# A change to a kernel

A Trainium2 kernel in raw Bass. Each change is traced through the code before it is run; then its result is given, and at the end why.

## The inputs

The reference program's inputs, by name, type and shape:

~~~text
x: float32 [4, 64, 128, 128]
L0_conv_w_qkv: float32 [128, 64]
L0_conv_gamma1: float32 [128]
L0_conv_beta1: float32 [128]
L0_conv_pos_relative: float32 [16, 255]
L0_conv_gate_qr: float32 [1]
L0_conv_gate_kr: float32 [1]
L0_conv_gate_v_pos: float32 [1]
L0_conv_gate_v: float32 [1]
L0_conv_gamma_att: float32 [24]
L0_conv_beta_att: float32 [24]
L0_conv_gamma_v: float32 [16]
L0_conv_beta_v: float32 [16]
L1_conv_weight: float32 [64, 64, 3, 3]
L1_conv_pg_weight: float32 [27, 64, 3, 3]
L1_conv_pg_bias: float32 [27]
L2_conv_weight_loc: float32 [64, 64, 3, 3]
L2_conv_weight_L: float32 [64, 64, 9, 9]
L2_conv_bias_loc: float32 [64]
L2_conv_bias_ro: float32 [64]
L2_conv_eps_w: float32 [64, 64, 9]
L2_conv_eps_b: float32 [64]
L3_conv_W1: float32 [64, 64]
L3_conv_b1: float32 [64]
L3_conv_W2: float32 [576, 64]
L3_conv_b2: float32 [576]
L3_conv_alpha: float32 []
~~~

## The kernel

This version passes the check below. Parts that the changes do not touch are left out, as marked.

~~~python
import concourse.bass as bass
from concourse import mybir
from contextlib import ExitStack
import numpy as np
F32 = mybir.dt.float32
BF16 = mybir.dt.bfloat16
I32 = mybir.dt.int32
ALU = mybir.AluOpType
ACT = mybir.ActivationFunctionType
AX = mybir.AxisListType
B, C, H, W = 4, 64, 128, 128
HW = H * W
HALF = H // 2
HEADS, QK, VD = 8, 4, 8
O2 = 128
KK = 9
STEPS = 5
NSEQ = 8
# ... lines 19 to 23 left out
V_GV, V_BV, V_PGB, V_BLOC, V_BRO, V_EPSB, V_B1, V_B2, V_ALPHA, V_W, V_EPS, NVEC = 12, 14, 16, 17, 18, 19, 20, 21, 30, 31, 32, 33
class Steps:
    def __init__(self, eng, sem, start=0):
        self.eng, self.sem, self.start, self.n = eng, sem, start, 0
# ... lines 28 to 35 left out
class Env:
    def __init__(self, nc, ctx):
        self.nc, self.ctx, self.count, self.of_layer = nc, ctx, 0, []
    def sem(self, name):
        self.count += 1
        self.of_layer.append(self.nc.alloc_semaphore(f"{name}_{self.count}"))
        return self.of_layer[-1]
# ... lines 43 to 49 left out
    def sb(self, name, shape, dt=F32):
        return self.ctx.enter_context(self.nc.sbuf_tensor(name, shape, dt))
def load_constants(env, const_dram):
    nc = env.nc
    loaded = env.loaded = env.ctx.enter_context(nc.semaphore("const_loaded"))
    env.loads = 16 * len(const_dram)
# ... lines 56 to 61 left out
def image_stats(env, x):
    nc = env.nc
    here, stated, link = env.sem("half_loaded0"), env.sem("half_stated"), env.sem("stats_chain")
# ... lines 65 to 90 left out
def group_norm(env, layer):
    nc = env.nc
    moments, summed, var_ready, rooted, link = (env.sem(n) for n in ("gn_moments", "gn_summed", "gn_var", "gn_root", "gn_chain"))
    with (
        nc.sbuf_tensor(f"gn_t{layer}", [128, 4, B], F32) as t,
        nc.psum_tensor(f"gn_p{layer}", [128, 2 * B], F32) as ps,
# ... lines 97 to 123 left out
def qkv_stats(env, x):
    nc = env.nc
    N = 2048
# ... lines 127 to 129 left out
    normed, projected, rectified, stated, link, rooted = (
        env.sem(n) for n in ("x_normed", "qkv_projected", "qkv_rectified", "qkv_stated", "qkv_chain", "qkv_root"))
    kept = env.sem("stats_kept")
    with (
# ... lines 134 to 138 left out
        nc.psum_tensor("qs_p", [128, 2, N], F32) as ps,
# ... lines 140 to 200 left out
def attention_stats(env, x, posrev, v_dram):
# ... lines 202 to 206 left out
        env.sem(n) for n in ("pos_loaded", "pos_grams", "pos_kept", "bc_made", "bc_kept", "ones_set"))
    staged, projected, evacuated, affine, grammed, used, v_scaled, v_stored, link, plink = (
        env.sem(n) for n in ("group_staged", "group_projected", "group_evacuated", "qk_affine", "grammed", "grams_used",
                             "v_affine", "v_stored", "grams_chain", "v_chain"))
    v_ready = env.sem("v_evacuated")
    v_stored1 = env.sem("v_stored1")
    with ExitStack() as m:
# ... lines 214 to 225 left out
        py = m.enter_context(nc.psum_tensor("as_py", [128, 2, 512], F32))
# ... lines 227 to 271 left out
        def _(act):
            act.wait_ge(ones_set, 4)
            with act.Fori(0, B) as b:
                if True:
                    with act.Fori(0, PER) as i:
                        for s in range(2):
                            u = (b * PER + i) * 2 + s
                            act.wait_ge(grammed, (b * PER + i) * 4)
                            for k in range(2):
                                act.wait_ge(projected, (b * PER + i) * 4 + 2 * s + k + 1)
                                src = py[:, k, :].rearrange("p (n f) -> p n f", n=4)
                                dst = yt[:, s, k, :, :].rearrange("p n (q f) -> p n q f", q=2)[:, :, :, 0:32]
# ... lines 284 to 391 left out
def attention_scales(env):
    nc = env.nc
    summed, var_ready, rooted, const_ready, const_made, link = (
        env.sem(n) for n in ("mom_summed", "att_var", "att_root", "att_const", "att_const_bc", "att_chain"))
# ... lines 396 to 445 left out
def split_qk(env, x, y1, y2):
    nc = env.nc
    N = 8 * H
    PER = W // 16
    img = [env.sem("image_loaded0"), env.sem("image_loaded1")]
    staged, projected, rectified, scaled, high, rest, middle, low = (
        env.sem(n) for n in ("sp_staged", "sp_projected", "sp_rectified", "sp_scaled", "sp_high", "sp_rest", "sp_middle", "sp_low"))
    stored = [env.sem("parts_stored0"), env.sem("parts_stored1")]
    with ExitStack() as m:
# ... lines 455 to 487 left out
        def _(dve):
            with dve.Fori(0, 2) as bb:
                for par in range(2):
                    b = bb * 2 + par
                    with dve.Fori(0, PER) as i:
# ... lines 493 to 507 left out
                        for s in range(2):
                            dve.wait_ge(scaled, 4 * v + 2 * s + 2)
# ... lines 510 to 524 left out
        def _(act):
            with act.Fori(0, B * PER) as v:
                for s in range(2):
                    act.wait_ge(projected, 2 * v + s + 1)
                    act.wait_ge(scaled, 4 * v)
                    nc.scalar.activation(z[:, s, :], ps[0:64, s, :], ACT.Relu).then_inc(rectified, 1)
                for s in range(2):
                    act.wait_ge(scaled, 4 * v + 2 * s + 2)
                    act.wait_ge(stored[s], 48 * v)
# ... lines 534 to 544 left out
def attention(env, posrev, y1, y2, v_dram, av_d, den_d, vp_d):
    nc = env.nc
    N = NSEQ * H
# ... lines 548 to 550 left out
    stored = [env.sem("block_stored0"), env.sem("block_stored1")]
# ... lines 552 to 557 left out
    GROUPS = ((0, 3), (24, 2), (40, 1))
    with ExitStack() as m:
# ... lines 560 to 577 left out
        rows = lambda y, t0, nt, r0, c: y[t0:t0 + nt, r0:r0 + c * HEADS, :]
        @block.sync
        def _(sp):
# ... lines 581 to 587 left out
            def load(k, s):
                px = bass.ds(k * N, N)
                for g, (r0, nt) in enumerate(GROUPS):
                    sp.dma_start(a[r0:r0 + 8 * nt, s, :, :],
                                 y2[0:nt, :, px].rearrange("t (r h) f -> (t r) h f", h=HEADS)).then_inc(arrived[s], 16)
                    q0 = 64 + r0 // 2
                    sp.dma_start(a[q0:q0 + 4 * nt, s, :, :],
                                 y1[0, 0:nt, :, px].rearrange("t (r h) f -> (t r) h f", h=HEADS)).then_inc(arrived[s], 16)
                    for e in range(nt):
                        sp.dma_start(kb[q0 + 4 * e:q0 + 4 * e + 4, s, :, :],
                                     y1[1, g, :, px].rearrange("(r h) f -> r h f", h=HEADS)).then_inc(arrived[s], 16)
# ... lines 599 to 603 left out
            def store(k, s):
                sp.wait_ge(av_out, 4 * k + 4)
                sp.wait_ge(vp_out, 4 * k + 4)
                for j in range(4):
                    src = o1[32 * j:32 * j + 9, s, :, :]
                    every4 = lambda d: d.rearrange("r (a f) p -> r a f p", f=4)[:, :, j, :]
                    sp.dma_start(every4(av_d[bass.ds(k, 1)].rearrange("o c h n p -> (o c) (h n) p")), src[0:8]
                                 ).then_inc(stored[s], 16)
                    sp.dma_start(every4(den_d[bass.ds(k, 1)].rearrange("o h n p -> o (h n) p")), src[8:9]
                                 ).then_inc(stored[s], 16)
                    sp.dma_start(vp_d[bass.ds(k, 1)].rearrange("o c h n p -> (o c) (h n) p")[:, :, 32 * j:32 * j + 32],
                                 o2[32 * j:32 * j + 8, s, :, :]).then_inc(stored[s], 16)
# ... lines 616 to 630 left out
            for s in range(2):
                sp.wait_ge(stored[s], 16 * STORES * NBLK // 2)
# ... lines 633 to 815 left out
        def _(act):
# ... lines 817 to 831 left out
            def av_to_sbuf(k, s, q):
                act.wait_ge(av_done, 4 * k + q + 1)
                if q == 0 and not (isinstance(k, int) and k < 2):
                    act.wait_ge(stored[s], stores(k, s))
# ... lines 836 to 839 left out
            def vp_to_sbuf(k, s, f):
                act.wait_ge(vp_done, 4 * k + f + 1)
                if f == 0 and not (isinstance(k, int) and k < 2):
                    act.wait_ge(stored[s], stores(k, s))
# ... lines 844 to 876 left out
def normalise_attention(env, av_d, den_d, vp_d, zav_d, zvp_d):
    nc = env.nc
    N = 2 * NSEQ * H
    PER = 4
    loaded = [env.sem("nz_loaded0"), env.sem("nz_loaded1")]
    stored = [env.sem("nz_stored0"), env.sem("nz_stored1")]
    den_in, turned, den_out = env.sem("sums_loaded"), env.sem("sums_inverted"), env.sem("sums_stored")
    av_ready, vp_ready, stated, kept, link = (
        env.sem(n) for n in ("nz_av", "nz_vp", "nz_stated", "nz_kept", "nz_chain"))
    summed, var_ready, rooted = env.sem("z_summed"), env.sem("z_var"), env.sem("z_root")
    with ExitStack() as m:
        sb = lambda n, s, d=F32: m.enter_context(nc.sbuf_tensor(n, s, d))
        av, vp, den = sb("nz_av", [128, 2, N]), sb("nz_vp", [128, 2, N]), sb("nz_den", [128, 2, N])
        inv = sb("nz_inv", [128, B, NSEQ * H])
# ... lines 891 to 895 left out
        def load(eng, b, i, s):
            for half in range(2):
                for e in range(2):
                    k = b * 16 + half * 8 + i * 2 + e
                    dst = lambda d: d[64 * half:64 * half + 64, s, e * 1024:e * 1024 + 1024]
                    src = lambda d: d[bass.ds(k, 1)].rearrange("o c h n p -> (o h) c (n p)")
                    eng.dma_start(dst(av), src(av_d)).then_inc(loaded[s], 16)
                    eng.dma_start(dst(vp), src(vp_d)).then_inc(loaded[s], 16)
                    eng.dma_start(dst(den), den_d[bass.ds(k, 1)].rearrange("o h n p -> (o h) (n p)")
                                  .rearrange("h (c f) -> h c f", c=1).broadcast_to([HEADS, VD, NSEQ * H])).then_inc(loaded[s], 16)
        @block.sync
        def _(sp):
            blocks = den_d.rearrange("(b k) h n p -> (k h) b (n p)", b=B)
            sp.dma_start(inv[:, :, :], blocks).then_inc(den_in, 16)
            sp.wait_ge(turned, 1)
            sp.dma_start(blocks, inv[:, :, :]).then_inc(den_out, 16)
            sp.wait_ge(den_out, 16)
            with sp.Fori(0, B) as b, sp.Fori(0, PER // 2) as i:
                v = b * (PER // 2) + i
                for s in range(2):
                    sp.wait_ge(stored[s], 32 * v)
                    load(sp, b, i * 2 + s, s)
        @block.scalar
        def _(act):
            with act.Fori(0, B) as b, act.Fori(0, PER // 2) as i:
                v = b * (PER // 2) + i
                for s in range(2):
                    w = bass.ds((i * 2 + s) * 16, 16)
                    for z, d, ready in ((av, zav_d, av_ready), (vp, zvp_d, vp_ready)):
                        act.wait_ge(ready, 2 * v + s + 1)
                        act.wait_ge(stated, (2 * v + s + 1) * 8)
                        act.dma_start(d.rearrange("b s r w p -> b (s r) w p")[bass.ds(b, 1), :, w, :].rearrange("o r w p -> (o r) (w p)"),
                                      z[:, s, :]).then_inc(stored[s], 16)
            for s in range(2):
                act.wait_ge(stored[s], 32 * B * PER // 2)
# ... lines 931 to 939 left out
        def _(dve):
            dve.wait_ge(den_in, 16)
            nc.vector.reciprocal(inv[:, :, :], inv[:, :, :]).then_inc(turned, 1)
# ... lines 943 to 980 left out
        def _(pe):
            pe.wait_ge(link, 4)
            nc.tensor.matmul(ps[:, 0:4], env.vavg[:, :], t[:, 0:2, :].rearrange("p a b -> p (a b)"),
                             start=True, stop=True).then_inc(summed, 1)
def add_attention(env, x, zav_d, zvp_d, x1):
# ... lines 986 to 988 left out
    stored = [env.sem("aa_stored0"), env.sem("aa_stored1")]
    scaled, mixed, summed, stated, aggregated, kept = (
        env.sem(n) for n in ("aa_scaled", "aa_mixed", "aa_summed", "aa_stated", "aa_aggr", "aa_kept"))
    with ExitStack() as m:
# ... lines 993 to 998 left out
        def _(sp):
            def load(b, s):
                for z, d in ((za, zav_d), (zp, zvp_d)):
                    sp.dma_start(z[:, s, :, :], d.rearrange("b s r w p -> b (s r) w p")[bass.ds(b, 1), :, :, P * s:P * s + P]
                                 .rearrange("o r w p -> (o r) w p")).then_inc(loaded[s], 16)
                for half in range(2):
                    sp.dma_start(xs[64 * half:64 * half + 64, s, :, :],
                                 x[bass.ds(b, 1), :, P * s:P * s + P, 64 * half:64 * half + 64].rearrange("o c h w -> (o c) h w")
                                 ).then_inc(loaded[s], 16)
# ... lines 1008 to 1014 left out
        def _(act):
            with act.Fori(0, B) as b:
                for s in range(2):
                    act.wait_ge(loaded[s], (b + 1) * 64)
                    nc.scalar.activation(zp[:, s, :, :], zp[:, s, :, :], ACT.Identity, scale=env.zc[:, 1:2], bias=env.zc[:, 2:3]
                                         ).then_inc(scaled, 1)
                for s in range(2):
                    act.wait_ge(summed, 2 * b + s + 1)
                    for half in range(2):
                        act.dma_start(x1[bass.ds(b, 1), :, P * s:P * s + P, 64 * half:64 * half + 64].rearrange("o c h w -> (o c) h w"),
                                      xo[64 * half:64 * half + 64, s, :, :]).then_inc(stored[s], 16)
            for s in range(2):
                act.wait_ge(stored[s], 32 * B)
        @block.vector
        def _(dve):
            with dve.Fori(0, B) as b:
                for s in range(2):
                    dve.wait_ge(scaled, 2 * b + s + 1)
# ... lines 1033 to 1035 left out
                    dve.wait_ge(stored[s], 32 * b)
# ... lines 1037 to 1050 left out
def load_padded(sp, xp, x, b, sem, read=None):
    img = x[bass.ds(b, 1)].rearrange("o c h w -> (o c) h w")
    sp.dma_start(xp[0:64, 1:H + 1, 1:W + 1], img).then_inc(sem, 16)
    sp.dma_start(xp[64:128, 0:H, 1:W + 1], img).then_inc(sem, 16)
# ... lines 1055 to 1063 left out
    for p0, p1, r0, r1 in ((0, 128, 1, H), (0, 64, H, H + 1), (64, 128, 0, 1)):
# ... lines 1065 to 1071 left out
def deformable(env, x1, pgw, dcw, table, x2):
    nc = env.nc
    G = H // 4
    x_in, wl, cleared, link, normed = (env.sem(n) for n in ("xp_loaded", "dcw_loaded", "borders_cleared", "dc_chain", "xp_normed"))
    xt_done, xt_out, t_stored, z_stored = (env.sem(n) for n in ("xt_done", "xt_out", "table_stored", "table_zeroed"))
    conv_done, conv_out, prt_done, mask_out, idx_ready = (
        env.sem(n) for n in ("offsets_done", "offsets_out", "offsets_turned", "mask_out", "indices_ready"))
# ... lines 1079 to 1081 left out
    st_out, o_done, o_out = (env.sem(n) for n in ("samples_out", "group_done", "group_out"))
    raw_in = [env.sem("raw_loaded0"), env.sem("raw_loaded1")]
# ... lines 1084 to 1086 left out
    with ExitStack() as m:
# ... lines 1088 to 1113 left out
        def pairs(eng, b, params, consume, begin=lambda b: None):
# ... lines 1115 to 1126 left out
        def _(sp):
# ... lines 1128 to 1138 left out
            def begin(b):
                if b:
                    sp.wait_ge(conv_done, b * G)
                sp.dma_start(xp[0:64, 1:H + 1, 1:W + 1], x1[b]).then_inc(x_in, 16)
                sp.dma_start(xp[64:128, 0:H, 1:W + 1], x1[b]).then_inc(x_in, 16)
# ... lines 1144 to 1150 left out
            for b in range(B):
                load_raw = lambda g, s: sp.dma_start(
                    raw[:, s, :], x1.rearrange("b c h w -> b c (h w)")[bass.ds(b, 1), :, bass.ds(g * 512, 512)]
                    .rearrange("o c f -> (o c) f")).then_inc(raw_in[s], 16)
                def params(g, s):
                    load_raw(g, s)
                def consume(g, s):
                    sp.wait_ge(o_out, b * G + g + 1)
# ... lines 1159 to 1182 left out
        def _(act):
# ... lines 1184 to 1192 left out
            for b in range(B):
                def params(g, s):
# ... lines 1195 to 1197 left out
                    nc.scalar.activation(off[0:32, :], pc[:, :], ACT.Identity, bias=env.vecs[0:32, V_PGB:V_PGB + 1]).then_inc(conv_out, 1)
# ... lines 1199 to 1209 left out
        def _(pe):
            pe.wait_ge(wl, 32)
            def begin(b):
                pe.wait_ge(normed, b + 1)
# ... lines 1214 to 1224 left out
            for b in range(B):
# ... lines 1226 to 1235 left out
                def consume(g, s):
# ... lines 1237 to 1245 left out
                    pe.wait_ge(o_out, n)
# ... lines 1247 to 1252 left out
        def _(dve):
# ... lines 1254 to 1270 left out
            def begin(b):
# ... lines 1272 to 1275 left out
                nc.vector.tensor_scalar(base[:, :, :, :], base0[:, :, :, :], 1.0, None, ALU.mult).then_inc(normed, 1)
                dve.wait_ge(normed, b + 1)
                assert c.n == PROLOGUE
            begin(0)
            for b in range(B):
# ... lines 1281 to 1308 left out
                def consume(g, s):
# ... lines 1310 to 1328 left out
                    dve.wait_ge(raw_in[s], (n - s) * 8 + 16)
                    dve.wait_ge(out_st[s], (n - s) * 8)
                    nc.vector.tensor_tensor(xo[:, s, :], po[:, :], raw[:, s, :], ALU.add).then_inc(o_out, 1)
                    dve.wait_ge(o_out, n + 1)
# ... lines 1333 to 1347 left out
def bayes_weights(env, ins, wst, bias):
    nc = env.nc
    loaded, e_ready, e_done, l_done, link = (env.sem(n) for n in ("bw_loaded", "bw_abs", "bw_exp", "bw_ln", "bw_chain"))
    with (
# ... lines 1352 to 1354 left out
        nc.sbuf_tensor("bw_low", [128, KK, KK], F32) as low,
# ... lines 1356 to 1359 left out
    ):
        N = C * KK
        @block.sync
        def _(sp):
            for dst, src in ((L[:, :, :, :], ins["l2_L"]), (loc[:, :, :], ins["l2_loc"]), (eps[:, :, :], ins["l2_eps"]),
                             (low[:, :, :], ins["lower"])):
                sp.dma_start(dst, src).then_inc(loaded, 16)
        @block.scalar
        def _(act):
            act.wait_ge(e_ready, 1)
            nc.scalar.activation(e[:, :], e[:, :], ACT.Exp, scale=-1.0).then_inc(e_done, 1)
# ... lines 1371 to 1405 left out
def convolution(env, ins, x2, x3):
# ... lines 1407 to 1409 left out
    normed, link, conv_done, o_out, stated, kept = (
        env.sem(n) for n in ("cv_x_normed", "cv_chain", "cv_done", "cv_out", "x3_stated", "x3_kept"))
    cleared = env.sem("cv_cleared")
    raw_in = [env.sem("cv_raw_loaded0"), env.sem("cv_raw_loaded1")]
    out_st = [env.sem("x3_stored0"), env.sem("x3_stored1")]
    with ExitStack() as m:
# ... lines 1416 to 1426 left out
        def ahead(eng, load, store):
            load(0, 0)
            with eng.Fori(0, G // 2 - 1) as i:
                load(2 * i + 1, 1)
                store(2 * i, 0)
                load(2 * i + 2, 0)
                store(2 * i + 1, 1)
            load(G - 1, 1)
            store(G - 2, 0)
            store(G - 1, 1)
        @block.sync
        def _(sp):
            def load_image(b):
                sp.wait_ge(cleared, 1)
                sp.dma_start(padded[b % 2][0:64, 1:H + 1, 1:W + 1], x2[b]).then_inc(x_in[b % 2], 16)
                sp.dma_start(padded[b % 2][64:128, 0:H, 1:W + 1], x2[b]).then_inc(x_in[b % 2], 16)
            load_image(0)
            for b in range(B):
# ... lines 1445 to 1448 left out
                def load(g, s):
                    sp.dma_start(raw[:, s, :], flat(x2, b, g)).then_inc(raw_in[s], 16)
                def store(g, s):
                    sp.wait_ge(o_out, b * G + g + 1)
                    sp.dma_start(flat(x3, b, g), xo[:, s, :]).then_inc(out_st[s], 16)
                ahead(sp, load, store)
# ... lines 1455 to 1457 left out
        def _(act):
            act.wait_ge(cleared, 1)
            for b in range(B):
                act.wait_ge(x_in[b % 2], 32 * (b // 2) + 32)
                for p0, p1, r0, r1 in ((0, 128, 1, H), (0, 64, H, H + 1), (64, 128, 0, 1)):
                    v = padded[b % 2][p0:p1, r0:r1, 1:W + 1]
                    nc.scalar.activation(v, v, ACT.Identity, scale=env.gsc[p0:p1, b:b + 1], bias=env.gsh[p0:p1, b:b + 1]
                                         ).then_inc(normed, 1)
        @block.tensor
        def _(pe):
            for b in range(B):
                with pe.Fori(0, G // 2) as i:
                    pe.wait_ge(normed, 3 * b + 3)
                    for s in range(2):
                        pe.wait_ge(o_out, b * G + 2 * i)
                        convolve(nc, po[:, s, :], wst, padded[b % 2], 8 * i + 4 * s).then_inc(conv_done, 1)
        @block.vector
        def _(dve):
            c = Steps(dve, link)
# ... lines 1477 to 1480 left out
            with dve.Fori(0, B) as b:
                with dve.Fori(0, G // 2) as i:
                    for s in range(2):
                        n = b * G + 2 * i + s
                        dve.wait_ge(conv_done, n + 1)
                        dve.wait_ge(raw_in[s], (n - s) * 8 + 16)
                        dve.wait_ge(out_st[s], (n - s) * 8)
                        nc.vector.scalar_tensor_tensor(out=xo[:, s, :], in0=po[:, s, :], scalar=bias[0:64, 0:1], in1=raw[:, s, :],
                                                       op0=ALU.add, op1=ALU.add).then_inc(o_out, 1)
                        dve.wait_ge(kept, n)
                        dve.wait_ge(o_out, n + 1)
                        nc.vector.bn_stats(now[:, s, :], xo[:, s, :]).then_inc(stated, 1)
                        dve.wait_ge(stated, n + 1)
                        nc.vector.tensor_scalar(st[:, :, :].rearrange("p b f -> p (b f)")[:, bass.ds(n * 6, 6)], now[:, s, :],
                                                1.0, None, ALU.mult).then_inc(kept, 1)
            dve.wait_ge(kept, B * G)
            full_moments(env, c, st)
def dynamic_filters(env, ins, x3, out):
# ... lines 1499 to 1505 stand in the diff
    ROWS = CH * R
    UPDATED = (STEPS - 1) * GR
    x_in = [env.sem(f"df_x_loaded{g}") for g in range(GR)]
    copied = [env.sem(f"df_rows_copied{g}") for g in range(GR)]
    w_in, normed, link, raw_in, stored = (env.sem(n) for n in (
        "df_w_loaded", "df_normed", "df_chain", "df_raw_loaded", "df_stored"))
    hidden, active, tapped, product, squared, nadded, sadded = (env.sem(n) for n in (
        "hidden_done", "gelu_done", "tap_done", "product_done", "square_done", "squares_added", "singles_added"))
    ysummed, nsummed, yjoined, njoined = (env.sem(n) for n in (
        "products_summed", "squares_summed", "y_joined", "n_joined"))
    rooted, logged, seeded, checked, scaled, refined, moved, stepout, o_out = (env.sem(n) for n in (
        "norm_done", "norm_logged", "inverse_seeded", "seed_checked", "chunk_scaled", "chunk_refined", "rows_moved",
        "last_step_added", "df_out"))
    negated = env.sem("alpha_negated")
    with ExitStack() as m:
        sb = lambda n, s, d=F32: m.enter_context(nc.sbuf_tensor(n, s, d))
        h = sb("df_h", [128, H + 2, PW])
        w1, wp, ws = sb("df_w1", [128, 128]), sb("df_wp", [128, 3, 128]), sb("df_ws", [128, 3, 128])
        pair = sb("df_pair", [128, 64])
        t = sb("df_t", [128, 2, N])
        inv, alpha = sb("df_inv", [128, CH, N]), sb("df_alpha", [128, 1])
        pr, sq = sb("df_pr", [128, RING, N]), sb("df_sq", [128, RING, N])
        yr, nr = sb("df_y", [128, 2, CH, N]), sb("df_n", [128, 2, CH, N])
        ro, yo = sb("df_raw", [128, CH, N]), sb("df_o", [128, CH, N])
        p1 = m.enter_context(nc.psum_tensor("df_p1", [128, N], F32))
        py = m.enter_context(nc.psum_tensor("df_py", [128, N], F32))
        pn = m.enter_context(nc.psum_tensor("df_pn", [128, N], F32))
        pk = m.enter_context(nc.psum_tensor("df_pk", [128, BANKS, N], F32))
        block = m.enter_context(nc.Block())
        rows = lambda n: n.rearrange("p (r w) -> p r w", w=W)
        top = lambda n: GROUPS[n // CH][2] * ROWS + n % CH * R
        centre = lambda n: h[:, top(n) + 1:top(n) + 1 + R:2, 1:W + 1]
        alternate = lambda x, b, g, s: x[b].rearrange("c (r two) w -> c r two w", two=2)[:, g * ROWS // 2:(g + 1) * ROWS // 2, s, :]
        def shifted(n, k):
            y = top(n) + (k % 2 if k < 6 else 2)
            kx = k // 2 if k < 6 else k - 6
# ... lines 1542 to 1557 stand in the diff
                sp.dma_start(h[64:128, y:y + ROWS:2, 1:W + 1], h[0:64, y + 1:y + 1 + ROWS:2, 1:W + 1]).then_inc(copied[g], 16)
            sp.wait_ge(link, 3)
            for g in range(GR):
                load(0, g)
# ... lines 1562 to 1593 stand in the diff
                    pe.wait_ge(normed, b * GR + g + 1)
                nc.tensor.matmul(p1[:, :], w1[:, :], centre(n), start=True, stop=True).then_inc(hidden, 1)
            def tap(n, k):
                j = KK * n + k
                if k == 0:
                    pe.wait_ge(active, n + 1)
                if j >= BANKS:
                    pe.wait_ge(squared, j - BANKS + 1)
                if k < 6:
                    p = slice(64 * (k % 2), 64 * (k % 2) + 64)
                    nc.tensor.matmul(pk[:, j % BANKS, :], wp[p, k // 2, :], t[p, n % 2, :], start=True, stop=True,
                                     tile_position=(64 * (k % 2), 0)).then_inc(tapped, 1)
                else:
                    nc.tensor.matmul(pk[:, j % BANKS, :], ws[:, k - 6, :], t[:, n % 2, :], start=True, stop=True).then_inc(tapped, 1)
            def sums(n):
                pe.wait_ge(product, KK * n + KK)
                if n:
                    pe.wait_ge(yjoined, n)
                for k in range(6):
                    s = k % 2
                    nc.tensor.matmul(py[64 * s:64 * s + 64, :], pair[:, :], pr[:, (KK * n + k) % RING, :], start=(k < 2), stop=False,
                                     tile_position=(0, 64 * s))
                for s in range(2):
                    last = nc.tensor.matmul(py[64 * s:64 * s + 64, :], env.ident[:, 64 * s:64 * s + 64],
                                            pr[:, (KK * n + 8) % RING, :], start=False, stop=True, tile_position=(0, 64 * s))
# ... lines 1619 to 1622 left out
                for s in range(2):
                    last = nc.tensor.matmul(pn[64 * s:64 * s + 64, :], pair[:, :], sq[:, (KK * n + s) % RING, :], start=True, stop=True,
                                            tile_position=(0, 64 * s))
                last.then_inc(nsummed, 1)
            pe.wait_ge(w_in, 64)
            hid(0)
            for n in range(NC):
# ... lines 1630 to 1633 left out
                if n + 1 < NC:
# ... lines 1635 to 1637 left out
            sums(NC - 1)
        @block.scalar
        def _(act):
            for dst, src in ((w1[:, :], ins["l3_w1"]), (wp[:, :, :], ins["l3_wp"]), (ws[:, :, :], ins["l3_ws"]), (pair[:, :], ins["pair"])):
                act.dma_start(dst, src).then_inc(w_in, 16)
            def norm(b, g):
                act.wait_ge(x_in[g], 32 * (b + 1))
                v = h[:, g * ROWS + 1:(g + 1) * ROWS + 1:2, 1:W + 1]
                nc.scalar.activation(v, v, ACT.Identity, scale=env.gsc[:, b:b + 1], bias=env.gsh[:, b:b + 1]).then_inc(normed, 1)
            def gelu(n):
# ... lines 1648 to 1650 left out
                nc.scalar.activation(t[:, n % 2, :], p1[:, :], ACT.Gelu, bias=env.vecs[:, V_B1:V_B1 + 1]).then_inc(active, 1)
            def square(n, k):
# ... lines 1653 to 1655 left out
                if k == 6 and n:
                    act.wait_ge(nsummed, n)
                act.wait_ge(product, j + 1)
                bias = V_B2 + (k // 2 if k < 6 else k - 3)
                nc.scalar.activation(sq[:, j % RING, :], pk[:, j % BANKS, :], ACT.Square, bias=env.vecs[:, bias:bias + 1]
                                     ).then_inc(squared, 1)
            def root(q, i):
                act.wait_ge(njoined, CH * q + 2 * i + 2)
                n = nr[:, q % 2, 2 * i:2 * i + 2, :]
                nc.scalar.activation(n, n, ACT.Sqrt).then_inc(rooted, 1)
# ... lines 1666 to 1673 stand in the diff
                act.wait_ge(logged, 2 * q + i + 1)
                n = inv[:, 2 * i:2 * i + 2, :]
                nc.scalar.activation(n, n, ACT.Exp, scale=-1.0).then_inc(seeded, 1)
            act.wait_ge(env.loaded, env.loads)
            for g in range(GR):
                norm(0, g)
            gelu(0)
            for n in range(NC):
                q, c = n // CH, n % CH
                for k in range(KK):
                    square(n, k)
                    if k == 5 and n + 1 < NC:
# ... lines 1686 to 1692 left out
                    if q >= 2 and (c, k) == (3, 2):
                        b, step, g = GROUPS[q - 2]
                        if step == STEPS - 1 and b + 1 < B:
                            norm(b + 1, g)
            for stage in (root, log, seed):
                for i in range(2):
                    stage(Q - 1, i)
        @block.gpsimd
        def _(pool):
            def add(n, into, other, earlier=0):
                pool.wait_ge(squared, KK * n + other + 1)
                if earlier:
                    pool.wait_ge(nadded, 6 * n + earlier)
                a = sq[:, (KK * n + into) % RING, :]
                nc.gpsimd.tensor_tensor(a, a, sq[:, (KK * n + other) % RING, :], ALU.add).then_inc(nadded, 1)
            def singles(n):
# ... lines 1709 to 1738 stand in the diff
            nc.vector.memset(h[0:64, 0:1, 1:W + 1], 0.0).then_inc(link, 1)
            nc.vector.memset(h[64:128, H:H + 1, 1:W + 1], 0.0).then_inc(link, 1)
            dve.wait_ge(link, 3)
            def join(n):
                q, c = n // CH, n % CH
                dve.wait_ge(ysummed, n + 1)
                dve.wait_ge(sadded, n + 1)
                nc.vector.tensor_tensor(yr[:, q % 2, c, :], py[:, :], pr[:, (KK * n + 6) % RING, :], ALU.add).then_inc(yjoined, 1)
# ... lines 1747 to 1785 stand in the diff
            for n in range(NC):
                q, c = n // CH, n % CH
                b, step, g = GROUPS[q]
                for k in range(KK):
                    j = KK * n + k
                    if k == 0:
                        dve.wait_ge(copied[g], 32 * (b * STEPS + step + 1))
                        if c == 0 and g:
                            dve.wait_ge(copied[g - 1], 32 * (b * STEPS + step + 1))
                    if k == 6 and c == CH - 1 and g + 1 < GR:
                        dve.wait_ge(copied[g + 1], 32 * (b * STEPS + step + 1))
                    dve.wait_ge(tapped, j + 1)
                    bias = V_B2 + (k // 2 if k < 6 else k - 3)
# ... lines 1799 to 1823 stand in the diff
        env.vecs = env.sb("vecs", [128, NVEC])
        env.mv = env.sb("mv", [128, B, 2])
        env.gsc = env.sb("gsc", [128, B])
        env.gsh = env.sb("gsh", [128, B])
        env.gavg = env.sb("gavg", [128, 128])
        env.ident = env.sb("ident", [128, 128])
        env.headsum = env.sb("headsum", [128, 128])
        env.same_head = env.sb("same_head", [128, 33])
        env.wqkv = env.sb("wqkv", [64, O2])
        env.s1 = env.sb("s1", [128, 1])
        env.t1 = env.sb("t1", [128, 1])
        env.tmp = env.sb("tmp", [128, 16])
        env.mom = env.sb("mom", [128, 3, 2])
        env.hconst = env.sb("hconst", [128, HEADS])
        env.alpha = env.sb("alpha", [64, 2])
        env.ab = env.sb("ab", [64, 4])
        env.vavg = env.sb("vavg", [128, 128])
        env.zc = env.sb("zc", [128, 3])
        env.coef = env.sb("coef", [128, 3])
        load_constants(env, [(env.vecs[:, :], ins["vecs"]), (env.gavg[:, :], ins["gavg"]), (env.ident[:, :], ins["ident"]),
# ... lines 1844 to 1849 left out
        v_dram = nc.dram_tensor("v_t", (B, W // 4, H, 4 * HEADS * 9), F32, kind="Internal").ap()
# ... lines 1851 to 1858 left out
        zav_d = nc.dram_tensor("zav_d", (B, 2, 64, W // 2, H), F32, kind="Internal").ap()
        zvp_d = nc.dram_tensor("zvp_d", (B, 2, 64, W // 2, H), F32, kind="Internal").ap()
        x1 = nc.dram_tensor("x1", (B, C, H, W), F32, kind="Internal").ap()
# ... lines 1862 to 1866 left out
        x2 = nc.dram_tensor("x2", (B, C, H, W), F32, kind="Internal").ap()
# ... lines 1868 to 1870 left out
        x3 = nc.dram_tensor("x3", (B, C, H, W), F32, kind="Internal").ap()
        convolution(env, ins, x2, x3)
        group_norm(env, 3)
        dynamic_filters(env, ins, x3, out)
def layout(i):
# ... lines 1876 to 1879 left out
    vecs = np.zeros((128, NVEC), np.float32)
    vecs[:, V_GAMMA1] = f["L0_conv_gamma1"][order]
    vecs[:, V_BETA1] = f["L0_conv_beta1"][order]
    heads = np.arange(128) % 8
    chead = np.arange(128) % 64 // 8
    for j in range(3):
        vecs[:, V_GATT + j] = f["L0_conv_gamma_att"][8 * j + heads]
        vecs[:, V_BATT + j] = f["L0_conv_beta_att"][8 * j + heads]
    for j in range(2):
        vecs[:, V_GV + j] = f["L0_conv_gamma_v"][8 * j + chead]
        vecs[:, V_BV + j] = f["L0_conv_beta_v"][8 * j + chead]
    for v, n in ((V_GATEQ, "gate_qr"), (V_GATEK, "gate_kr"), (V_GATEV, "gate_v"), (V_GATEVP, "gate_v_pos")):
        vecs[:, v] = f["L0_conv_" + n][0]
# ... lines 1893 to 1955 left out
~~~

## The check

Each version is built for the chip and then run in the instruction-level simulator with its race detector on. The run must end, and the outputs must be finite and agree with the reference within bounds. A version can fail by a data race, a semaphore race, a deadlock, NaN or inf, wrong values, a read of memory that it has not written, or a refusal by the build. The simulator fills memory that was never written with NaN and refuses most reads of bytes that still belong to an earlier tile.

## Change 1, to the kernel above

~~~diff
--- before.py
+++ after.py
@@ -1499,7 +1499,7 @@
     nc = env.nc
     CH, GR, R = 4, 4, 8
     N = R // 2 * W
-    BANKS, RING = 5, 15
+    BANKS, RING, LAG = 5, 15, 6
     GROUPS = [(b, step, g) for b in range(B) for step in range(STEPS) for g in range(GR)]
     Q = len(GROUPS)
     NC = Q * CH
@@ -1542,16 +1542,28 @@
             return h[:, y:y + R:2, kx:kx + W]
         def updates(b, step, g):
             return b * UPDATED + (step - 1) * GR + g + 1
+        def wait_update(eng, n):
+            b, step, g = GROUPS[n // CH]
+            if step < STEPS - 1:
+                eng.wait_ge(moved, CH * updates(b, step + 1, g) - CH + n % CH + 1)
+            else:
+                eng.wait_ge(stepout, CH * (b * GR + g) + n % CH + 1)
         @block.sync
         def _(sp):
             def load(b, g):
                 for s in range(2):
                     sp.dma_start(h[64 * s:64 * s + 64, g * ROWS + 1:(g + 1) * ROWS + 1:2, 1:W + 1], alternate(x3, b, g, s)
                                  ).then_inc(x_in[g], 16)
-            def load_raw(b, g):
-                for s in range(2):
-                    sp.dma_start(ro[64 * s:64 * s + 64, :, :].rearrange("p c (r w) -> p (c r) w", w=W), alternate(x3, b, g, s)
-                                 ).then_inc(raw_in, 16)
+            def piece(x, o):
+                b, g, i = o // (CH * GR), o // CH % GR, o % CH
+                return [(alternate(x, b, g, s)[:, R // 2 * i:R // 2 * i + R // 2, :], slice(64 * s, 64 * s + 64)) for s in range(2)]
+            def load_raw(o):
+                for src, p in piece(x3, o):
+                    sp.dma_start(rows(ro[p, o % CH, :]), src).then_inc(raw_in, 16)
+            def store(o):
+                sp.wait_ge(o_out, o + 1)
+                for dst, p in piece(out, o):
+                    sp.dma_start(dst, rows(yo[p, o % CH, :])).then_inc(stored, 16)
             def copy(g):
                 y = g * ROWS
                 sp.dma_start(h[0:64, y + 2:y + 2 + ROWS:2, 1:W + 1], h[64:128, y + 1:y + 1 + ROWS:2, 1:W + 1]).then_inc(copied[g], 16)
@@ -1562,32 +1574,36 @@
             for g in range(GR):
                 sp.wait_ge(normed, g + 1)
                 copy(g)
+            for o in range(CH):
+                load_raw(o)
             for b, step, g in GROUPS:
-                if step == STEPS - 2 and g == 0:
-                    load_raw(b, 0)
                 if step < STEPS - 1:
                     sp.wait_ge(moved, CH * updates(b, step + 1, g))
                     copy(g)
-                else:
+                    continue
+                for i in range(CH):
+                    o = CH * (b * GR + g) + i
+                    store(o)
+                    if o + CH < CH * B * GR:
+                        load_raw(o + CH)
+                    if i == 1 and g and b + 1 < B:
+                        sp.wait_ge(normed, (b + 1) * GR + g)
+                        copy(g - 1)
+                if b + 1 < B:
                     sp.wait_ge(stepout, CH * (b * GR + g + 1))
-                    if b + 1 < B:
-                        load(b + 1, g)
-                    sp.wait_ge(o_out, CH * (b * GR + g + 1))
-                    for s in range(2):
-                        sp.dma_start(alternate(out, b, g, s), yo[64 * s:64 * s + 64, :, :].rearrange("p c (r w) -> p (c r) w", w=W)
-                                     ).then_inc(stored, 16)
-                    if g + 1 < GR:
-                        load_raw(b, g + 1)
-                    if b + 1 < B:
-                        sp.wait_ge(normed, (b + 1) * GR + g + 1)
+                    load(b + 1, g)
+                    if g == GR - 1:
+                        sp.wait_ge(normed, (b + 2) * GR)
                         copy(g)
-            sp.wait_ge(stored, 32 * B * GR)
+            sp.wait_ge(stored, 32 * CH * B * GR)
         @block.tensor
         def _(pe):
             def hid(n):
                 b, step, g = GROUPS[n // CH]
                 if n:
                     pe.wait_ge(active, n)
+                if n >= LAG + 1:
+                    wait_update(pe, n - LAG - 1)
                 if step:
                     pe.wait_ge(moved, CH * updates(b, step, g))
                 else:
@@ -1666,8 +1682,8 @@
             def log(q, i):
                 act.wait_ge(rooted, 2 * q + i + 1)
                 if q:
+                    act.wait_ge(checked, CH * (q - 1) + 2 * i + 2)
                     act.wait_ge(scaled, CH * (q - 1) + 2 * i + 2)
-                    act.wait_ge(checked, CH * (q - 1) + 2 * i + 2)
                 nc.scalar.activation(inv[:, 2 * i:2 * i + 2, :], nr[:, q % 2, 2 * i:2 * i + 2, :], ACT.Ln,
                                      bias=env.vecs[:, V_EPS:V_EPS + 1]).then_inc(logged, 1)
             def seed(q, i):
@@ -1709,30 +1725,24 @@
                 pool.wait_ge(product, KK * n + 8)
                 a = pr[:, (KK * n + 6) % RING, :]
                 nc.gpsimd.tensor_tensor(a, a, pr[:, (KK * n + 7) % RING, :], ALU.add).then_inc(sadded, 1)
-            def scale(q, i):
+            def scale(n):
+                q, i = n // CH, n % CH
                 pool.wait_ge(seeded, 2 * q + i // 2 + 1)
-                pool.wait_ge(yjoined, CH * q + i + 1)
+                pool.wait_ge(yjoined, n + 1)
                 y = yr[:, q % 2, i, :]
                 nc.gpsimd.tensor_tensor(y, y, inv[:, i, :], ALU.mult).then_inc(scaled, 1)
             for n in range(NC):
-                q, c = n // CH, n % CH
                 add(n, 0, 2)
                 add(n, 1, 3)
-                if q and c == 2:
-                    scale(q - 1, 1)
                 add(n, 0, 4, 1)
                 add(n, 1, 5, 2)
-                if q and c == 2:
-                    scale(q - 1, 2)
+                if n >= LAG - 1:
+                    scale(n - LAG + 1)
                 singles(n)
                 add(n, 6, 7)
-                if q and c == 2:
-                    scale(q - 1, 3)
                 add(n, 6, 8, 5)
-                if q and c == 1:
-                    scale(q - 1, 0)
-            for i in range(CH):
-                scale(Q - 1, i)
+            for n in range(NC - LAG + 1, NC):
+                scale(n)
         @block.vector
         def _(dve):
             nc.vector.memset(h[:, :, 0:PW:PW - 1], 0.0).then_inc(link, 1)
@@ -1747,39 +1757,38 @@
                 dve.wait_ge(nsummed, n + 1)
                 dve.wait_ge(nadded, 6 * n + 6)
                 nc.vector.tensor_tensor(nr[:, q % 2, c, :], pn[:, :], sq[:, (KK * n + 6) % RING, :], ALU.add).then_inc(njoined, 1)
-            def check(q, i):
-                n = nr[:, q % 2, i, :]
+            def check(n):
+                q, i = n // CH, n % CH
                 dve.wait_ge(seeded, 2 * q + i // 2 + 1)
-                nc.vector.scalar_tensor_tensor(out=n, in0=n, scalar=env.vecs[:, V_EPS:V_EPS + 1], in1=inv[:, i, :],
+                dve.wait_ge(active, min(n + LAG + 1, NC))
+                if n:
+                    wait_update(dve, n - 1)
+                nc.vector.scalar_tensor_tensor(out=p1[:, :], in0=nr[:, q % 2, i, :], scalar=env.vecs[:, V_EPS:V_EPS + 1], in1=inv[:, i, :],
                                                op0=ALU.add, op1=ALU.mult).then_inc(checked, 1)
-            def refine(q, i):
-                y = yr[:, q % 2, i, :]
-                dve.wait_ge(checked, CH * q + i + 1)
-                dve.wait_ge(scaled, CH * q + i + 1)
-                nc.vector.scalar_tensor_tensor(out=y, in0=nr[:, q % 2, i, :], scalar=-2.0, in1=y, op0=ALU.add, op1=ALU.mult
-                                               ).then_inc(refined, 1)
-            def update(q, i):
-                b, step, g = GROUPS[q]
-                n = CH * q + i
+            def refine(n):
+                dve.wait_ge(checked, n + 1)
+                dve.wait_ge(scaled, n + 1)
+                nc.vector.scalar_tensor_tensor(out=p1[:, :], in0=p1[:, :], scalar=-2.0, in1=yr[:, n // CH % 2, n % CH, :],
+                                               op0=ALU.add, op1=ALU.mult).then_inc(refined, 1)
+            def update(n):
+                b, step, g = GROUPS[n // CH]
                 dve.wait_ge(refined, n + 1)
-                y = rows(yr[:, q % 2, i, :])
                 if step < STEPS - 1:
-                    nc.vector.scalar_tensor_tensor(out=centre(n), in0=y, scalar=alpha[:, 0:1], in1=centre(n), op0=ALU.mult, op1=ALU.add
-                                                   ).then_inc(moved, 1)
+                    nc.vector.scalar_tensor_tensor(out=centre(n), in0=rows(p1[:, :]), scalar=alpha[:, 0:1], in1=centre(n),
+                                                   op0=ALU.mult, op1=ALU.add).then_inc(moved, 1)
                 else:
-                    o = CH * (b * GR + g) + i
+                    o = CH * (b * GR + g) + n % CH
                     if o >= CH:
-                        dve.wait_ge(stored, 32 * (o // CH))
-                    nc.vector.scalar_tensor_tensor(out=rows(yo[:, i, :]), in0=y, scalar=alpha[:, 0:1], in1=centre(n), op0=ALU.mult, op1=ALU.add
-                                                   ).then_inc(stepout, 1)
-            def residual(q, i):
-                b, step, g = GROUPS[q]
-                o = CH * (b * GR + g) + i
-                dve.wait_ge(raw_in, 32 * (o // CH + 1))
-                dve.wait_ge(stepout, o + 1)
-                nc.vector.tensor_tensor(yo[:, i, :], yo[:, i, :], ro[:, i, :], ALU.add).then_inc(o_out, 1)
-            CHECK = {(1, 6): 0, (1, 8): 1, (2, 1): 2, (2, 3): 3}
-            REFINE = {(2, 5): 0, (2, 7): 1, (3, 1): 2, (3, 3): 3}
+                        dve.wait_ge(stored, 32 * (o - CH + 1))
+                    nc.vector.scalar_tensor_tensor(out=rows(yo[:, o % CH, :]), in0=rows(p1[:, :]), scalar=alpha[:, 0:1], in1=centre(n),
+                                                   op0=ALU.mult, op1=ALU.add).then_inc(stepout, 1)
+            def residual(n):
+                b, step, g = GROUPS[n // CH]
+                if step == STEPS - 1:
+                    o = CH * (b * GR + g) + n % CH
+                    dve.wait_ge(raw_in, 32 * (o + 1))
+                    dve.wait_ge(stepout, o + 1)
+                    nc.vector.tensor_tensor(yo[:, o % CH, :], yo[:, o % CH, :], ro[:, o % CH, :], ALU.add).then_inc(o_out, 1)
             dve.wait_ge(env.loaded, env.loads)
             nc.vector.tensor_scalar(alpha[:, :], env.vecs[:, V_ALPHA:V_ALPHA + 1], -1.0, None, ALU.mult).then_inc(negated, 1)
             dve.wait_ge(negated, 1)
@@ -1799,25 +1808,14 @@
                     nc.vector.scalar_tensor_tensor(out=rows(pr[:, j % RING, :]), in0=rows(pk[:, j % BANKS, :]),
                                                    scalar=env.vecs[:, bias:bias + 1], in1=shifted(n, k), op0=ALU.add, op1=ALU.mult
                                                    ).then_inc(product, 1)
-                    if q >= 2 and c == 0 and k < CH:
-                        update(q - 2, k)
-                    if q >= 2 and c == 0 and 4 <= k < 4 + CH and GROUPS[q - 2][1] == STEPS - 1:
-                        residual(q - 2, k - 4)
+                    if n >= LAG and k < 4:
+                        (check, refine, update, residual)[k](n - LAG)
                     if k == 5 and n:
                         join(n - 1)
-                    if q and (c, k) in CHECK:
-                        check(q - 1, CHECK[c, k])
-                    if q and (c, k) in REFINE:
-                        refine(q - 1, REFINE[c, k])
             join(NC - 1)
-            for i in range(CH):
-                check(Q - 1, i)
-                refine(Q - 1, i)
-            for q in (Q - 2, Q - 1):
-                for i in range(CH):
-                    update(q, i)
-                for i in range(CH):
-                    residual(q, i)
+            for n in range(NC - LAG, NC):
+                for stage in (check, refine, update, residual):
+                    stage(n)
 def program(nc, ins, out):
     with ExitStack() as ctx:
         env = Env(nc, ctx)
~~~

### Trace

1. The hunks in order.
- Constants: LAG=6. With CH=GR=4 and R=8, N=512, Q=80, NC=320.
- `wait_update` is new, on `moved` and `stepout`.
- SP: raw input and output move per chunk (`piece`, `load_raw(o)`, `store(o)`), touching `ro`, `yo`, `raw_in`, `stored`. Next-image `copy` moves to `copy(g-1)`.
- PE: `hid` gains a wait on the update of chunk n-7.
- ACT: two waits in `log` swap places.
- Pool: `scale(n)` runs 5 chunks behind.
- DVE: `check` and `refine` write PSUM `p1`. `update` reads it. All four stages run 6 chunks behind, at k=0..3. The tail covers 314..319.

2. Space and operands. `p1`, `py`, `pn` and the five `pk` tiles are 2 KiB each, so eight banks as before, with no new allocation. `check` reads `nr` and `inv` from SBUF; `refine` reads `p1` plus `yr`; `update` reads `p1` plus `h`. Each has at most one PSUM tensor input, and the PSUM writes are F32. The Trainium skill's PSUM page allows both.

3. Does `p1` collide between PE, ACT and DVE? In DVE chunk n=6, `check(0)` waits `active >= 7`, so `gelu(6)` has finished. `hid(7)` waits `wait_update(pe, 0)`: step 0, `updates(0,1,0)=1`, so `moved >= 4-4+0+1 = 1`. Hence PE writes bank `p1` only after `update(0)`. Middle: n=100 has `check(94)` wait `active >= 101`, and `hid(101)` wait for update 94. Last: `check(319)` waits `min(326,320)=320` and update 318. The bank passes PE to ACT to DVE and back by completion counts. Within DVE, `checked`, `refined` and `wait_update(dve, n-1)` link the write chain. Closed.

4. Can `hid` cause a cycle? `hid(n+1)` needs `update(n-6)`, at DVE chunk n after product k=2, hence only the first three taps of chunk n. The PE loop order is partly left out (lines 1630 to 1637), so its position relative to those taps cannot be read. Nothing printed shows a cycle.

5. Pool and ACT. `scale(m)` runs at Pool chunk m+5; `refine(m)` at DVE chunk m+6, k=1. `log(q,1)` waits `checked >= 4q`, met by `check(4q-1)` at DVE chunk 4q+5, k=0. Its `njoined` requirement, through `rooted`, is met by `join(4q+3)` at chunk 4q+4, k=5. The ACT position of `log` is left out. Swapping two waits both required changes nothing about what holds afterwards. `yr[q % 2, c]` is rewritten by the join at chunk 4q+c+1; its old value's refine ran at 4q+c-2 on the same engine, where `update` then waits for it through `refined`. Closed as far as printed.

6. Rows of `h`. `update(m)` writes odd rows of chunk m. Their readers are `hid(m)`, the odd-k products of chunk m, and the earlier copy, covered by `copied[g]`. `copy(g)` writes even rows also read by group g+1's first chunk; for group q it waits for `update(4q+3)`, at DVE chunk 4q+9, past product chunk 4q+4. For a next image, `copy(g-1)` follows `store` at i=1, whose `o_out` comes from chunk 4q+1 at DVE chunk 4q+7, again past chunk 4q's products. Closed.

7. SP progress at an image change. Let q' be the last-step group 0. `load(b+1,0)` needs `stepout` of chunk 4q'+3, at DVE 4q'+9; `norm(b+1,0)` is at ACT chunk 4q'+11. `copy(0)` follows, needed at chunk 4q'+16. `copy(1)` follows ACT 4q'+15, needed at 4q'+19, k=6. `copy(2)` follows 4q'+19, needed at 4q'+23. `copy(3)` follows 4q'+23, needed at 4q'+27. Each is ahead, so no deadlock appears.

8. Does each `raw_in` count identify the load it stands for? Removed code had one `load_raw(b,g)` pair outstanding, and DVE waited `32 * (o // CH + 1)`, the total of all issued pairs. The new prologue is:
`for o in range(CH): load_raw(o)`
with no wait between. Each call issues two DMAs adding 16 to the same `raw_in`: eight DMAs in flight, 128 increments. The first residual is chunk 64 (step 4, g=0), o=0, and it waits `dve.wait_ge(raw_in, 32 * (o + 1))`, which is 32. The two DMAs of o=0 should supply that 32, yet `raw_in` alone does not tell them from the pairs for o=1, 2, 3. The DMA page of the Trainium skill says completion is not FIFO per issuing engine, and warns that two DMAs sharing one semaphore in flight let a later one's early completions fill the count. Is anything else ordering load 0 before DVE? `load_raw(o+4)` is issued only after `store(o)` waits `o_out`, which comes later than this residual. No other DVE wait names `raw_in`. The long time before chunk 64+6=70 makes arrival likely but is not a synchronisation edge. On `raw_in` alone, the wait can be met by different increments.

9. Does it persist? For o=4, wait 160, loads 4, 5, 6 and 7 can be outstanding: same ambiguity. At the end, o=63 waits 2048, the full total, which is exact, but earlier waits such as o=4's are not.

10. `stored` likewise. `update` for o=4 waits `32 * (4 - 4 + 1) = 32`, to reuse `yo` slot 0. SP may by then have issued stores 1, 2 and 3, since each needs only `o_out` 2, 3, 4. Those increments can fill 32 while store 0 still reads slot 0. This is a second ambiguous wait, with a possible write-after-read race on `yo` behind it. The final `sp.wait_ge(stored, 32 * CH * B * GR)` = 2048 is the full total and is sound.

11. Weighing. The `p1` handover, row hazards and SP ordering hold as printed. The fault met first is `raw_in >= 32` at o=0 with eight unordered DMAs in flight; `stored >= 32` follows at o=4. The ambiguity comes from the issue structure rather than chance timing, so a race detector should report the semaphore before any stale value or `yo` overwrite shows. The forecast is a semaphore race.

Verdict before the run: it fails with a semaphore race (chance of passing: 8 in 100).

### Result

The version failed with a semaphore race.

~~~text
SemaphoreRace: DVE (I-44179) waits for semaphore $141 df_stored_191 >= 32, which can be met by SP (I-14231) (incremented it to 16), SP (I-14232) (incremented it to 32) and also by SP (I-14246) (incremented it to 112), SP (I-14247) (incremented it to 128): on hardware the wait may pass after either.
~~~

## Trying a fix

Step 10 found this wait. The increments to 16 and 32 are `store(0)`'s, those to 112 and 128 `store(3)`'s; no edge orders the latter after DVE's `df_stored_191 >= 32`. Step 8's `raw_in` has the same slip. Each buffer slot needs its own semaphore.

~~~diff
--- before.py
+++ after.py
@@ -1508,6 +1508,7 @@
     x_in = [env.sem(f"df_x_loaded{g}") for g in range(GR)]
     copied = [env.sem(f"df_rows_copied{g}") for g in range(GR)]
-    w_in, normed, link, raw_in, stored = (env.sem(n) for n in (
-        "df_w_loaded", "df_normed", "df_chain", "df_raw_loaded", "df_stored"))
+    w_in, normed, link = (env.sem(n) for n in ("df_w_loaded", "df_normed", "df_chain"))
+    raw_in = [env.sem(f"df_raw_loaded{i}") for i in range(CH)]
+    stored = [env.sem(f"df_stored{i}") for i in range(CH)]
     hidden, active, tapped, product, squared, nadded, sadded = (env.sem(n) for n in (
         "hidden_done", "gelu_done", "tap_done", "product_done", "square_done", "squares_added", "singles_added"))
@@ -1560,9 +1561,9 @@
             def load_raw(o):
                 for src, p in piece(x3, o):
-                    sp.dma_start(rows(ro[p, o % CH, :]), src).then_inc(raw_in, 16)
+                    sp.dma_start(rows(ro[p, o % CH, :]), src).then_inc(raw_in[o % CH], 16)
             def store(o):
                 sp.wait_ge(o_out, o + 1)
                 for dst, p in piece(out, o):
-                    sp.dma_start(dst, rows(yo[p, o % CH, :])).then_inc(stored, 16)
+                    sp.dma_start(dst, rows(yo[p, o % CH, :])).then_inc(stored[o % CH], 16)
             def copy(g):
                 y = g * ROWS
@@ -1596,5 +1597,6 @@
                         sp.wait_ge(normed, (b + 2) * GR)
                         copy(g)
-            sp.wait_ge(stored, 32 * CH * B * GR)
+            for i in range(CH):
+                sp.wait_ge(stored[i], 32 * B * GR)
         @block.tensor
         def _(pe):
@@ -1780,5 +1782,5 @@
                     o = CH * (b * GR + g) + n % CH
                     if o >= CH:
-                        dve.wait_ge(stored, 32 * (o - CH + 1))
+                        dve.wait_ge(stored[o % CH], 32 * (o // CH))
                     nc.vector.scalar_tensor_tensor(out=rows(yo[:, o % CH, :]), in0=rows(p1[:, :]), scalar=alpha[:, 0:1], in1=centre(n),
                                                    op0=ALU.mult, op1=ALU.add).then_inc(stepout, 1)
@@ -1787,5 +1789,5 @@
                 if step == STEPS - 1:
                     o = CH * (b * GR + g) + n % CH
-                    dve.wait_ge(raw_in, 32 * (o + 1))
+                    dve.wait_ge(raw_in[o % CH], 32 * (o // CH + 1))
                     dve.wait_ge(stepout, o + 1)
                     nc.vector.tensor_tensor(yo[:, o % CH, :], yo[:, o % CH, :], ro[:, o % CH, :], ALU.add).then_inc(o_out, 1)
~~~

Each slot carries one pair of DMAs between waits: `load_raw(o + CH)` follows `o_out` of chunk `o`, hence its `raw_in` wait, and `store(o)` follows the `stored` wait in `update`. Each slot ends at 32 * 16 = 512. Six more semaphores are allocated, and the one reported, $141, leaves likely room below 256. The main remaining risk is another fault hidden by the first, since the positions of `hid` and `log` are left out. Chance of passing: 83 in 100.

The patched version passed the check.

The pass confirms that, in the simulator, the patched version, not run on a chip, clears the race. It cures the fault: `store(o + CH)` follows the `stored[o % CH]` wait that guards the slot. No per-chunk overlap is given up. "Each buffer slot needs its own semaphore" is too strong, since SP waiting for each store's completion before it issues the next would also serve. No run tested the `raw_in` hunk alone.

## Why change 1 failed

The deciding rule is in the Trainium skill's DMA page: completion is not FIFO per issuing engine, and DMAs in flight on one semaphore can fill each other's count. Before the change, one group's store pair was outstanding: the next waited for `o_out`, which DVE raised only after its own `stored` wait for the full total issued. On a chip. DVE could overwrite `yo` slot 0 while store 0 still reads it; not run there.

The trace in hindsight. Step 10 holds the reported fault.

Step 11 is false in ranking "`raw_in >= 32` at o=0" as the fault met first: the message reports the `stored` wait. DVE reaches the `raw_in` wait earlier in program order (chunk 70 against 74), yet it was not the one reported; no run shows why. The patched version splits `raw_in` too, so it lacks that doubt.

Step 6 is false in "the odd-k products of chunk m": of the odd k, k = 1, 3 and 5 read odd rows, while k = 7 starts at `top(n) + 2` and reads even rows. Its conclusion stands.

Steps 4 and 5 rested partly on left-out PE and ACT lines. The patched version leaves the `p1` handover and the order of issue on SP unchanged and passes.

To carry over. When a transfer is split into chunks, count how many DMAs can be in flight on its semaphore at each wait: a wait below the issued total, with more unordered DMAs in flight than it counts, needs one semaphore per slot, or an order between the transfers, for buffer-reuse waits on stores as well as for loads.
